# A change to a kernel

A Trainium2 kernel in raw Bass. Each change is traced through the code before it is run; then its result is given, and at the end why.

## The inputs

From the reference program:

~~~python
kernel_name = 'mk_gnn_resnorm_d4_gnn_r64_7ea0d1'
~~~

The reference program's inputs, by name, type and shape:

~~~text
x: float32 [100000, 128]
src: int32 [25000]
dst: int32 [25000]
edge_attr3_10x16: float32 [25000, 10, 16]
edge_weight: float32 [25000]
L0_gnn_W1: float32 [128, 160]
L0_gnn_b1: float32 [128]
L0_gnn_W2: float32 [128, 128]
L0_gnn_b2: float32 [128]
L1_gnn_W_self: float32 [128, 128]
L1_gnn_b_self: float32 [128]
L1_gnn_W_neigh: float32 [128, 128]
L1_gnn_b_neigh: float32 [128]
L2_gnn_w_s: float32 [128, 128]
L2_gnn_w_n: float32 [128, 128]
L3_gnn_W1: float32 [3, 128, 256]
L3_gnn_b1: float32 [256]
L3_gnn_W2: float32 [3, 256, 128]
L3_gnn_b2: float32 [128]
~~~

## The kernel

This version passes the check below. Parts that the changes do not touch are left out, as marked.

~~~python
from contextlib import ExitStack
import concourse.bass as bass
from concourse import mybir
F32 = mybir.dt.float32
F16 = mybir.dt.float16
I32 = mybir.dt.int32
U8 = mybir.dt.uint8
ALU = mybir.AluOpType
ACT = mybir.ActivationFunctionType
P = 128
NODES = 100000
EDGES = 25000
ATTR = 160
HID = 256
# ... lines 15 to 19 left out
BLOCKS = -(-NODES // 512)
# ... lines 21 to 23 left out
EPS = 1e-5
RING = 4
ALONE = 91
PARTS = 3
# ... lines 28 to 64 left out
    def less(self, k):
        return Turn(self.c - k)
    def lin(self, scale, add=0):
        return scale * self.c + add
    def inside(self, n):
        return 0 <= self.c < n
class Signal:
    def __init__(self, sem, per, turns):
        self.sem, self.per, self.start, at = sem, per, {}, 0
# ... lines 74 to 76 left out
    def value(self, p, g, back=0, k=None):
        return g.less(back).lin(self.per[p], self.start[p] + (self.per[p] if k is None else k))
    def wait(self, eng, p, g, back=0, k=None):
        if g.c >= back:
            eng.wait_ge(self.sem, self.value(p, g, back, k))
class Transfer:
    def __init__(self, sems, n, turns):
        self.sems, self.n, self.start, self.end = sems, n, {}, {}
        at = [0] * len(sems)
        for p in n:
            self.start[p] = tuple(at)
            at = [a + 16 * n[p] * len(range(j, turns[p], len(sems))) for j, a in enumerate(at)]
# ... lines 89 to 91 left out
    def wait(self, eng, p, g, back=0):
        if g.c >= back:
            g = g.less(back)
            j = g.c % len(self.sems)
            eng.wait_ge(self.sems[j], self.start[p][j] + 16 * self.n[p] * (g.c // len(self.sems) + 1))
# ... lines 97 to 102 left out
def gnn_kernel(nc, x, src, dst, attr, ew, W1, b1, W2, b2, Wself, bself, Wneigh, bneigh, ws, wn, G1, gb1, G2, gb2, out):
    ctx = ExitStack()
    with ctx:
        def sb(name, shape, dt=F32):
            return ctx.enter_context(nc.sbuf_tensor(name, shape, dt))
# ... lines 108 to 122 left out
        def block_of(t, g):
            if g.c == BLOCKS - 1:
                return t[LAST_BLOCK:NODES, :].rearrange("(p k) d -> p k d", k=4)
            return one(t[0:(BLOCKS - 1) * 512, :].rearrange("(q p k) d -> q p k d", p=P, k=4), g)
        dst_in = sb("dst_in", [P, 2, 513], I32)
        same = sb("same", [P, SLOTS], U8)
        dst_col, ew_col, lap_w, mask, winv = (sb(n, [P, TILES]) for n in ("dst_col", "ew_col", "lap_w", "mask", "winv"))
        src_g, dst_g, rows_of_src, rows_of_lap, out_row = (
            sb(n, [P, TILES], I32) for n in ("src_g", "dst_g", "rows_of_src", "rows_of_lap", "out_row"))
        look_idx = sb("look_idx", [P, TILES, 2], I32)
        looked = sb("looked", [P, TILES, 4])
        zero_i = sb("zero_i", [P, 4], I32)
        ident, center, half_center, ones, A1, wn_c, ws_sb, wn_sb, W1Ta, W2T = (
            sb(n, [P, P]) for n in ("ident", "center", "half_center", "ones", "A1", "wn_c", "ws_sb", "wn_sb", "W1Ta", "W2T"))
        W1Tb = sb("W1Tb", [33, P])
        G02, Gm1, G2x2 = (sb(n, [P, HID]) for n in ("G02", "Gm1", "G2x2"))
        V02 = sb("V02", [P, 2, P])
        V12 = sb("V12", [P, 2, HID])
        c0h, b1c, b2h, gb2_row = (sb(n, [P, P]) for n in ("c0h", "b1c", "b2h", "gb2_row"))
# ... lines 142 to 149 stand in the diff
        y3 = sb("y3", [P, 2, 4, P])
        hT = sb("hT", [P, 2, 4, P])
        rows, hb = sb("rows", [P, RING, 4, HID]), sb("hb", [P, 2, 4, HID])
        zeros = sb("zeros", [P, P])
        unused = sb("unused", [P, 4, P], mybir.dt.bfloat16)
        ssum, tmpv, negm, off3 = (sb(n, [P, 2, 4]) for n in ("ssum", "tmpv", "negm", "off3"))
        bn = sb("bn", [P, 3, 4, 6])
        mv = sb("mv", [P, 3, 2, 4, 2])
        sd, rs = sb("sd", [P, 4, 2, 4]), sb("rs", [P, 4, 2, 4])
        agg, pre_b, yTm = (sb(n, [P, 2, 4, P]) for n in ("agg", "pre_b", "yTm"))
        y1m, y3m = sb("y1m", [P, RING, 4, P]), sb("y3m", [P, 4, P])
        hTm = [sb(f"hTm{n}", [P, 2, 4, P]) for n in range(2)]
        bnm, mvm = sb("bnm", [P, 4, 6]), sb("mvm", [P, RING, 4, 2])
        sdm, rsm, offm = (sb(n, [P, RING, 4]) for n in ("sdm", "rsm", "offm"))
        G02c, gb2_col, gb1c_col = sb("G02c", [P, HID]), sb("gb2_col", [P, 1]), sb("gb1c_col", [P, 2])
        xe, oe = (sb(n, [P, RING, 4, P]) for n in ("xe", "oe"))
        agg_a, agg_b = x3, x3b
        hTs = (hT, u2)
        agg_w = x3b
        pre_in = (x3b, pre_b)
        ps = ctx.enter_context(nc.psum_tensor("ps", [P, 8, 512], F32))
        def bank(n):
# ... lines 172 to 177 stand in the diff
            return row.unsqueeze(1).to_broadcast([P, 4, row.shape[1]])
        turns = {"tgt0": QUADS, "src0": QUADS, "nodes": BLOCKS, "L1": QUADS, "L2": QUADS, "T1": QUADS,
                 "T2": QUADS, "LH": QUADS, "LA": QUADS, "LB": QUADS}
# ... lines 181 to 183 left out
        def signal(name, per):
            per = per if isinstance(per, dict) else {p: 1 for p in per.split()}
            return Signal(sem(name), per, turns)
        def transfer(name, at_once=2, **n):
            return Transfer([sem(f"{name}_{j}") for j in range(at_once)], n, turns)
        x_gathered = transfer("x_gathered", tgt0=4, src0=4)
# ... lines 190 to 192 left out
        x_in = transfer("x_in", RING, nodes=1)
# ... lines 194 to 199 left out
        out_st = transfer("out_st", tgt0=1, src0=1, nodes=1)
        oe_st = transfer("oe_st", RING, L1=1, L2=1, T1=1, T2=1, LH=1, LA=1)
        more_st = transfer("more_st", RING, src0=1, T1=1, T2=1, LH=1)
        x3_st = transfer("x3_st", src0=1)
# ... lines 204 to 210 stand in the diff
        x1_made, x1_most, rs1, x2_made, h_biased, off2 = (
            signal(n, "src0") for n in ("x1_made", "x1_most", "rs1", "x2_made", "h_biased", "off2"))
        same_made, ew_put, ws_turned, ws_taken, ws_max = (
            signal(n, "tgt0") for n in ("same_made", "ew_put", "ws_turned", "ws_taken", "ws_max"))
        weighed = signal("weighed", "L1 T1 T2 LH LA")
        carried = signal("carried", {p: 2 if p in ("tgt0", "LH") else 1 for p in AGG})
        step = signal("step", {"tgt0": 2, "L1": 1, "L2": 1, "LA": 1})
        off_e = signal("off_e", "tgt0")
        bn_e, mv_e = signal("bn_e", "tgt0 L1 L2 LA"), signal("mv_e", "tgt0 L1 L2 LA")
# ... lines 220 to 227 stand in the diff
        softplus, ln_e = signal("softplus", {"tgt0": 4}), signal("ln_e", "tgt0")
        sd_e = signal("sd_e", "tgt0 L1 L2 LA")
        turned_kept = signal("turned_kept", "L1 L2 T1")
# ... lines 231 to 238 stand in the diff
        turned = signal("turned", "L1 L2 T1 LA")
        lap_turned = signal("lap_turned", "T1")
        first_product = signal("first_product", "tgt0 T1 T2")
        product = signal("product", "tgt0 L1 L2 T2 LH")
        h_turned = signal("h_turned", {"T2": 2})
        loaded, pads, zeroed, tables_st, fixed, vstep, tstep, astep, pstep, alink, dlink, products_in, hots, counted = (
            sem(n) for n in ("loaded", "pads", "zeroed", "tables_st", "fixed", "vstep", "tstep", "astep", "pstep",
# ... lines 246 to 272 left out
        iotas = y3[:, 0].rearrange("p k d -> p (k d)").bitcast(F16)
        iota_bin, iota_lane = iotas[:, 0:BINS], iotas[:, BINS:BINS + P]
        table = rows[:].rearrange("p a k d -> p (a k d)")[:, 0:2 * BINS].rearrange("p (n c) -> p n c", c=2)
        raw_G1 = flat(x3)[:, 0:3 * HID].rearrange("p (n d) -> p n d", n=3)
        raw_G2 = flat(x3b)[:, 0:6 * P].rearrange("p (n d) -> p n d", n=6)
        raw = yTa[:].rearrange("p k d -> p (k d)")
        raw_W1, raw_W2, raw_Ws = raw[:, 0:ATTR], raw[:, ATTR:ATTR + P], raw[:, ATTR + P:ATTR + 2 * P]
        raw_Wn, Bm, BtC, bcol = (yTb[:, n, :] for n in range(4))
        spb, gcol = (yTc[:, n, :] for n in range(2))
        wide_rows = rows[:].rearrange("p a k d -> p (a k d)")
        staged, staged_f = (wide_rows[:, n * 1024:(n + 1) * 1024].rearrange("p (a j d) -> p a j d", a=4, j=2) for n in range(2))
        lists = [ps[:, 6 + a // 2, (a % 2) * TILES:(a % 2 + 1) * TILES] for a in range(4)]
# ... lines 285 to 292 stand in the diff
            def load(dst_ap, src_ap):
                sp.dma_start(dst_ap, src_ap).then_inc(loaded, 16)
            def row(v):
                return v.rearrange("(a n) -> a n", a=1)
            with nc.allow_non_contiguous_dma("edge lists with an edge per partition; columns of biases"):
                sp.wait_ge(pads, 1)
                for a, v, n in ((0, src, EDGES), (1, dst, EDGES), (2, dst[1:EDGES], EDGES - 1), (3, ew, EDGES)):
                    v = v.bitcast(F32) if a < 3 else v
                    for part, at, rows_, wide_ in ((0, 0, P, P), (1, P * P, FULL - P, P), (1, FULL * P, 1, n - FULL * P)):
                        p0 = FULL - P if rows_ == 1 else 0
                        sp.dma_start(staged[p0:p0 + rows_, a, part, 0:wide_],
# ... lines 304 to 308 left out
                load(ws_sb[:, :], ws)
# ... lines 310 to 324 left out
            sp.wait_ge(vstep, V_TABLE)
# ... lines 326 to 350 left out
            def tgt0_turn(g):
# ... lines 352 to 357 left out
                sp.dma_start(quad_of(state1, g), outb[:, g.b]).then_inc(out_st.of(g), 16)
# ... lines 359 to 364 left out
            out_st.wait_all(sp, "tgt0")
            leave(sp)
            def src0_turn(g):
                for signal_, g_, t, buf, tr in ((x1_made, g, state1, outb, out_st), (x2_made, g.less(2), state2, x3b, more_st),
                                                (x3_made, g.less(2), state3, x3, x3_st), (h_kept, g.less(4), state_h, hb, h_st)):
                    if g_.inside(QUADS):
                        signal_.wait(sp, "src0", g_)
                        if signal_ is x1_made:
                            x1_most.wait(sp, "src0", g_)
                        sp.dma_start(quad_of(t, g_, 1), buf[:, g_.b]).then_inc(tr.of(g_), 16)
            enter(sp, "src0")
            run_turns(QUADS, 4, src0_turn)
            for tr in (out_st, more_st, x3_st, h_st):
                tr.wait_all(sp, "src0")
            leave(sp)
            def x_load(g):
                if g.inside(BLOCKS):
                    y0_made.wait(sp, "nodes", g, back=RING)
                    sp.dma_start(xin[:, g.r], block_of(x, g)).then_inc(x_in.of(g), 16)
            def node_part(q):
                g, part = Turn(q // PARTS - 1), q % PARTS
                g4 = g.less(4)
                if part == 0:
                    x_load(g.less(-4))
                if part == 1 and g4.inside(BLOCKS):
                    final_made.wait(sp, "nodes", g4)
                    if g4.c == BLOCKS - 1:
                        out_st.wait(sp, "nodes", g4, back=1)
                    sp.dma_start(block_of(out, g4), outb[:, g4.b]).then_inc(out_st.of(g4), 16)
            enter(sp, "nodes")
            for c in range(3):
                x_load(Turn(c))
            for q in range(PARTS * ALONE):
# ... lines 398 to 403 left out
            def merged_pass(p, state=None, store=None):
# ... lines 405 to 444 left out
                for c in range(QUADS + TAIL[p]):
# ... lines 446 to 454 left out
                    if p == "LA" and c == LAST_TURNS:
                        out_st.wait_all(sp, "nodes")
                        y0_made.wait(sp, "nodes", Turn(BLOCKS - 1))
# ... lines 458 to 468 left out
        def _(pool):
            gp = nc.gpsimd
            gp.memset(zeros[:, :], 0.0).then_inc(pstep, 1)
            gp.memset(ident[:, :], 0.0)
            gp.memset(W1Tb[:, :], 0.0)
# ... lines 474 to 480 stand in the diff
                             pattern=[[-1, P]], channel_multiplier=1).then_inc(pstep, 1)
            gp.iota(rows_of_src[:, :], pattern=[[512, QUADS], [1, 4]], base=SLOTS, channel_multiplier=4)
            gp.iota(rows_of_lap[:, :], pattern=[[0, TILES]], base=SLOTS, channel_multiplier=1)
            gp.iota(s2_i, pattern=[[1, TILES]], base=1, channel_multiplier=0)
            gp.iota(s_i, pattern=[[0, TILES]], base=0, channel_multiplier=1)
            gp.iota(flat(u2)[:, 0:BINS].bitcast(I32), pattern=[[1, BINS]], base=0, channel_multiplier=0).then_inc(pstep, 1)
# ... lines 487 to 489 left out
            pool.wait_ge(vstep, V_COLS)
# ... lines 491 to 522 left out
            def make_y0(p, g):
                (x_in if p == "nodes" else x_gathered).wait(pool, p, g)
                y0_turned.wait(pool, p, g, back=2)
                bn0.wait(pool, p, g, back=2)
                if p == "src0":
                    x1_most.wait(pool, p, g, back=2)
                    x1_made.wait(pool, p, g, back=2)
                gp.tensor_tensor(y0[:, g.b], xin[:, g.r if p == "nodes" else g.b], all4(c0h[:, :]), ALU.add)\
                    .then_inc(y0_made.sem, 1)
            def src0_turn(g):
# ... lines 533 to 535 left out
                if g.inside(QUADS):
                    rs0.wait(pool, "src0", g)
                    out_st.wait(pool, "src0", g, back=2)
                    gp.tensor_scalar(outb[:, g.b, 3, :], y0[:, g.b, 3, :], mv[:, 0, g.b, 3, 0:1], rs[:, 0, g.b, 3:4],
                                     ALU.subtract, ALU.mult).then_inc(x1_made.sem, 1)
            def src_rows(g):
                g = g.less(-3)
                if g.inside(QUADS):
                    gather("src0", g, x, src_g, xin, g.b, P, x_gathered, [(y0_made, 2)])
            enter(pool, "src0")
            for c in range(2):
                gather("src0", Turn(c), x, src_g, xin, c, P, x_gathered, [])
            make_y0("src0", Turn(0))
            gather("src0", Turn(2), x, src_g, xin, 0, P, x_gathered, [(y0_made, 2)])
# ... lines 550 to 552 left out
                for j, c in ((n // TILES, n % TILES) for n in at):
                    gp.indirect_dma_start(out=looked[:, c, 2 * j:2 * j + 2], out_offset=None, in_=node_table,
                                          in_offset=bass.IndirectOffsetOnAxis(ap=look_idx[:, c, j:j + 1], axis=0))\
                        .then_inc(look_in[j], 16)
# ... lines 557 to 564 stand in the diff
            make_y0("nodes", Turn(0))
            for q in range(PARTS * ALONE):
                node_part(q)
                look(dealt(LOOKS_ALONE, q, PARTS * ALONE))
# ... lines 569 to 604 left out
        def _(dve):
# ... lines 606 to 649 left out
            v.drain().then_inc(vstep, 1)
# ... lines 651 to 662 left out
            def weights_alone():
# ... lines 664 to 674 left out
                v.tensor_scalar(gcol, ones[:, :], gb2_col[:, :], None, ALU.mult)
# ... lines 676 to 679 left out
            def weights_turned():
                dve.wait_ge(tstep, T_TURNED)
# ... lines 682 to 684 left out
                v.scalar_tensor_tensor(Bm, bank(6)[:, 3, :], 0.5, ident[:, :], ALU.mult, ALU.add).then_inc(vstep, 1)
            def weights_folded():
                dve.wait_ge(tstep, T_FOLDED)
                v.tensor_copy(BtC, bank(7)[:, 0, :]).then_inc(vstep, 1)
                v.tensor_copy(wn_c[:, :], bank(7)[:, 1, :])
                v.tensor_copy(b1c[:, :], bank(7)[:, 2, :])
                v.scalar_tensor_tensor(c0h[:, :], bank(7)[:, 3, :], 0.5, b2h[:, :], ALU.mult, ALU.add)
# ... lines 692 to 704 stand in the diff
                one_hot(g)
            run_turns(TILES, 0, tile_turn)
            dve.wait_ge(tstep, T_COUNTED)
# ... lines 708 to 713 left out
            v.drain().then_inc(vstep, 1)
            leave(dve)
            def dev(n, b, k):
                return rs[:, n, b, k:k + 1]
# ... lines 718 to 739 left out
            def tgt0_finish(g):
                p = "tgt0"
                product.wait(dve, p, g)
                v.scalar_tensor_tensor(y3[:, 0], bank(6), 0.5, all4(b2h[:, :]), ALU.mult, ALU.add).then_inc(step.sem, 1)
# ... lines 744 to 746 left out
                v.tensor_tensor(y1[:, g.b], y3[:, 0], xin[:, g.b], ALU.add).then_inc(step.sem, 1)
# ... lines 748 to 755 left out
            def tgt0_turn(g):
                p = "tgt0"
                g1, g2, g3 = (g.less(k) for k in (1, 2, 3))
                if g1.inside(QUADS):
                    ws_turned.wait(dve, p, g1)
                    ws_max.wait(dve, p, g1, back=1)
                    v.tensor_scalar(tmpv[:, 0, :], ps[:, 4, 0:4], 1.0, None, ALU.max).then_inc(ws_taken.sem, 1)
# ... lines 763 to 768 left out
                if g1.inside(QUADS):
                    ws_taken.wait(dve, p, g1)
                    v.reciprocal(winv[:, 4 * g1.c:4 * g1.c + 4], tmpv[:, 0, :]).then_inc(ws_max.sem, 1)
# ... lines 772 to 778 left out
            def dev(n, b, k):
                return rs[:, n, b, k:k + 1]
# ... lines 781 to 788 left out
            def src0_turn(g):
                p, n = "src0", QUADS
                g1, g2, g3 = (g.less(k) for k in (1, 2, 3))
                if g.inside(n):
                    y0_made.wait(dve, p, g)
                    stats(0, y0[:, g.b], bn0)
                    bn0.wait(dve, p, g)
                    x1_made.wait(dve, p, g, back=2)
                    aggregate(0, g.b, mv0)
                if g2.inside(n):
                    sd2.wait(dve, p, g2)
                    x3_made.wait(dve, p, g2, back=2)
                    v.reciprocal(rs[:, 2, g2.b, :], sd[:, 2, g2.b, :]).then_inc(rs2.sem, 1)
                    rs2.wait(dve, p, g2)
                    v.tensor_tensor(off3[:, g2.b, :], negm[:, g2.b, :], rs[:, 2, g2.b, :], ALU.mult).then_inc(off2.sem, 1)
                if g.inside(n):
                    sd0.wait(dve, p, g)
                    v.reciprocal(rs[:, 0, g.b, :], sd[:, 0, g.b, :]).then_inc(rs0.sem, 1)
                    rs0.wait(dve, p, g)
                    p1_made.wait(dve, p, g)
                    y1_turned.wait(dve, p, g, back=2)
                    squared.wait(dve, p, g, back=2)
# ... lines 811 to 814 left out
                    i.then_inc(y1_made.sem, 1)
                    out_st.wait(dve, p, g, back=2)
# ... lines 817 to 820 left out
                if g1.inside(n):
                    p2_made.wait(dve, p, g1)
                    y1_made.wait(dve, p, g1)
                    x3_made.wait(dve, p, g1, back=2)
                    v.scalar_tensor_tensor(u2[:, g1.b], bank(4), 0.0, y1[:, g1.b], ALU.max, ALU.add)\
                        .then_inc(u2_made.sem, 1)
                    u2_made.wait(dve, p, g1)
# ... lines 828 to 831 left out
                    v.tensor_scalar(negm[:, g1.b, :], mv[:, 1, g1.b, :, 0], -1.0, None, ALU.mult)
                    squared.wait(dve, p, g1)
                    v.scalar_tensor_tensor(tmpv[:, g1.b, :], ssum[:, g1.b, :], EPS / P, mv[:, 1, g1.b, :, 1],
                                           ALU.mult, ALU.add).then_inc(tv2.sem, 1)
                    sd1.wait(dve, p, g1)
                    v.reciprocal(rs[:, 1, g1.b, :], sd[:, 1, g1.b, :]).then_inc(rs1.sem, 1)
                if g3.inside(n):
                    h_made.wait(dve, p, g3)
                    h_st.wait(dve, p, g3, back=2)
                    v.tensor_tensor(hb[:, g3.b], wide(5), all4(gb1_row[:, :]), ALU.add).then_inc(h_biased.sem, 1)
            enter(dve, "src0")
            run_turns(QUADS, 5, src0_turn)
            leave(dve)
            def node_part(q):
                p, n = "nodes", BLOCKS
                g, part = Turn(q // PARTS - 1), q % PARTS
# ... lines 848 to 873 stand in the diff
                        stats(1, u2[:, g1.b], bn2)
                    if g3.inside(n):
                        bn3.wait(dve, p, g3)
# ... lines 877 to 879 left out
                        aggregate(1, g1.b, mv2)
                    if gn.inside(n):
                        y0_made.wait(dve, p, gn)
# ... lines 883 to 890 stand in the diff
                        bn0.wait(dve, p, gn)
                        aggregate(0, gn.b, mv0)
                    if g3.inside(n):
                        sd3.wait(dve, p, g3)
                        final_made.wait(dve, p, g3, back=2)
                        v.reciprocal(rs[:, 3, g3.b, :], sd[:, 3, g3.b, :]).then_inc(rs3.sem, 1)
                    if g1.inside(n):
                        sd2.wait(dve, p, g1)
                        v.reciprocal(rs[:, 2, g1.b, :], sd[:, 2, g1.b, :]).then_inc(rs2.sem, 1)
                    if g3.inside(n):
# ... lines 901 to 906 stand in the diff
                        for k in range(4):
                            i = v.scalar_tensor_tensor(x3[:, g1.b, k, :], u2[:, g1.b, k, :], dev(2, g1.b, k), gb2_row[:, :],
                                                       ALU.mult, ALU.add)
                        i.then_inc(x3_made.sem, 1)
                    if g2.inside(n):
                        p3_made.wait(dve, p, g2)
# ... lines 913 to 918 stand in the diff
                v.tensor_scalar(i_has, code, float(P), None, ALU.is_ge)
                link(v.tensor_scalar(i_row, code, float(P), -float(P), ALU.max, ALU.add))
                link(v.tensor_copy(i_code, i_row))
# ... lines 922 to 926 left out
                for r in (rows_of_src, rows_of_lap):
                    link(v.tensor_tensor(i_step, i_row, r[:, :], ALU.subtract))
# ... lines 929 to 945 left out
            def merged_pass(p):
# ... lines 947 to 984 left out
                def root_inverse(g):
                    sd_e.wait(dve, p, g)
                    v.reciprocal(rsm[:, g.r, :], sdm[:, g.r, :]).then_inc(rs_e.sem, 1)
# ... lines 988 to 1040 left out
        def _(act):
# ... lines 1042 to 1046 left out
            a.activation(sp_col[:, :], sp_col[:, :], ACT.Exp, scale=-1.0).then_inc(alink, 1)
            act.wait_ge(alink, 2)
            a.activation(sp_col[:, :], sp_col[:, :], ACT.Ln, scale=0.5, bias=HALF).then_inc(astep, 1)
            act.wait_ge(tstep, T_COUNTED)
# ... lines 1051 to 1053 left out
            def keep(p, g, kept, made, free, out_ap, bk):
                made.wait(act, p, g)
                for s, back in free:
                    s.wait(act, p, g, back=back)
                a.activation(out_ap, bank(bk), ACT.Copy).then_inc(kept.sem, 1)
            def root(p, g, s, made, out_ap, in_ap, bias, scale=1.0):
                made.wait(act, p, g)
                a.activation(out_ap, in_ap, ACT.Sqrt, scale=scale, bias=bias).then_inc(s.sem, 1)
            def softplus_of(g):
# ... lines 1063 to 1065 left out
                a.activation(log, made, ACT.Abs, bias=b1_col[:, :]).then_inc(softplus.sem, 1)
                a.activation(lin, made, ACT.Relu, bias=b1_col[:, :]).then_inc(softplus.sem, 1)
                softplus.wait(act, p, g, k=1)
                a.activation(log, log, ACT.Exp, scale=-1.0).then_inc(softplus.sem, 1)
                softplus.wait(act, p, g, k=3)
                a.activation(log, log, ACT.Ln, scale=0.5, bias=HALF).then_inc(softplus.sem, 1)
            def tgt0_norm(g):
                off_e.wait(act, "tgt0", g)
                out_st.wait(act, "tgt0", g, back=2)
                for k in range(4):
                    i = a.activation(outb[:, g.b, k, :], y1[:, g.b, k, :], ACT.Identity, bias=off3[:, g.b, k:k + 1],
                                     scale=rs[:, 0, g.b, k:k + 1])
                i.then_inc(out_made.sem, 1)
            def tgt0_root(g):
                mv_e.wait(act, "tgt0", g)
                a.activation(sd[:, 0, g.b, :], mv[:, 0, g.b, :, 1], ACT.Ln, bias=EPS4).then_inc(ln_e.sem, 1)
                ln_e.wait(act, "tgt0", g)
                a.activation(rs[:, 0, g.b, :], sd[:, 0, g.b, :], ACT.Exp, scale=-0.5).then_inc(sd_e.sem, 1)
# ... lines 1084 to 1091 left out
            def src0_turn(g):
                p, n = "src0", QUADS
                g1, g2, g3, g4 = (g.less(k) for k in (1, 2, 3, 4))
# ... lines 1095 to 1109 left out
                if g1.inside(n):
                    squares(p, g1)
                    squared.wait(act, p, g1)
                    a.activation(sd[:, 1, g1.b, :], ssum[:, g1.b, :], ACT.Sqrt, scale=1.0 / P, bias=EPS1).then_inc(sd1.sem, 1)
                if g2.inside(n):
                    off2.wait(act, p, g2)
                    x3_turned.wait(act, p, g2, back=2)
                    x3_st.wait(act, p, g2, back=2)
                    for k in range(4):
                        i = a.activation(x3[:, g2.b, k, :], u2[:, g2.b, k, :], ACT.Identity, bias=off3[:, g2.b, k:k + 1],
                                         scale=rs[:, 2, g2.b, k:k + 1])
                    i.then_inc(x3_made.sem, 1)
                if g4.inside(n):
                    h_biased.wait(act, p, g4)
                    a.activation(hb[:, g4.b], hb[:, g4.b], ACT.Relu).then_inc(h_kept.sem, 1)
            def squares(p, g):
                y1_made.wait(act, p, g)
                tv2.wait(act, p, g, back=2)
                squared.wait(act, p, g, back=1)
                for k in range(4):
                    i = a.activation(unused[:, k, :], y1[:, g.b, k, :], ACT.Square, accum_out=ssum[:, g.b, k:k + 1])
                i.then_inc(squared.sem, 1)
            enter(act, "src0")
            run_turns(QUADS, 5, src0_turn)
            leave(act)
            def node_part(q):
                p, n = "nodes", BLOCKS
                g, part = Turn(q // PARTS - 1), q % PARTS
# ... lines 1138 to 1146 stand in the diff
                            i = a.activation(outb[:, g4.b, k, :], y3[:, g4.b, k, :], ACT.Identity,
                                             bias=off3[:, g4.b, k:k + 1], scale=rs[:, 3, g4.b, k:k + 1])
                        i.then_inc(final_made.sem, 1)
                if part == 1:
                    if g2.inside(n):
                        p3_made.wait(act, p, g2, back=1)
                        for j in range(2):
# ... lines 1154 to 1171 stand in the diff
            leave(act)
            def merged_pass(p, weight=None):
                width = HID if p == "LH" else P
                def weigh(g):
# ... lines 1176 to 1178 left out
                    for k in range(4):
                        c = 4 * g.c + k
                        i = a.activation(rows[:, g.r, k, 0:width], rows[:, g.r, k, 0:width], ACT.Copy, scale=weight[:, c:c + 1])
                    i.then_inc(weighed.sem, 1)
                def scaled(g):
                    oe_st.wait(act, p, g, back=RING)
                    (rs_e if p == "L1" else off_m).wait(act, p, g)
                    for k in range(4):
                        if p == "L1":
                            i = a.activation(oe[:, g.r, k, :], y1m[:, g.r, k, :], ACT.Copy, scale=rsm[:, g.r, k:k + 1])
                        else:
                            i = a.activation(oe[:, g.r, k, :], y1m[:, g.r, k, :], ACT.Identity,
                                             bias=offm[:, g.r, k:k + 1], scale=rsm[:, g.r, k:k + 1])
# ... lines 1192 to 1204 left out
                def turn(g):
# ... lines 1206 to 1222 left out
                    if p == "T2" and g1.inside(QUADS):
                        pre_added.wait(act, p, g1)
                        a.activation(flat(hTm[g1.b]), flat(hTm[g1.b]), ACT.Relu).then_inc(unfolded.sem, 1)
# ... lines 1226 to 1248 left out
        def _(pe):
# ... lines 1250 to 1266 left out
            pe.wait_ge(vstep, V_COLS)
            def turn_weights():
                pe.wait_ge(loaded, 16 * LOADS)
                t.transpose(bank(6)[:, 0, :], raw_W1[:, 0:P], ident[:, :])
                t.transpose(ps[0:32, 6, P:2 * P], raw_W1[:, P:ATTR], ident[:, :])
                t.transpose(bank(6)[:, 2, :], raw_W2, ident[:, :])
                t.transpose(bank(6)[:, 3, :], raw_Ws, ident[:, :]).then_inc(tstep, 1)
            def fold_weights():
                pe.wait_ge(vstep, V_WEIGHTS)
                t.matmul(bank(7)[:, 0, :], Bm, center[:, :], start=True, stop=True)
                t.matmul(bank(7)[:, 1, :], raw_Wn, half_center[:, :], start=True, stop=True)
                t.matmul(bank(7)[:, 2, :], bcol, half_center[:, :], start=True, stop=True)
                t.matmul(bank(7)[:, 3, :], spb, W2T[:, :], start=True, stop=True).then_inc(tstep, 1)
            def fold_last():
                pe.wait_ge(vstep, V_BTC)
                t.matmul(bank(6)[:, 0, :], BtC, center[:, :], start=True, stop=True)
                t.matmul(ps[:, 6, P:P + HID], center[:, :], G02[:, :], start=True, stop=True).then_inc(tstep, 1)
# ... lines 1284 to 1292 stand in the diff
                    weights_at[g.c]()
            run_turns(TILES, 0, tile_turn)
            t.drain().then_inc(tstep, 1)
            leave(pe)
            def turn4(p, g, s, source, bk):
                for k in range(4):
                    i = t.transpose(bank(bk)[:, k, :], source[:, k, :], ident[:, :])
                i.then_inc(s.sem, 1)
# ... lines 1301 to 1343 left out
            def products(s, g, bk, lhs, w):
                for k in range(4):
                    i = t.matmul(bank(bk)[:, k, :], lhs[:, k, :], w[:, :], start=True, stop=True)
                i.then_inc(s.sem, 1)
            def src0_turn(g):
                p, n = "src0", QUADS
                g1, g3 = g.less(1), g.less(3)
                if g.inside(n):
                    y0_made.wait(pe, p, g)
                    y0T_kept.wait(pe, p, g, back=1)
                    turn4(p, g, y0_turned, y0[:, g.b], 0)
                if g1.inside(n):
                    y1_made.wait(pe, p, g1)
                    y1T_kept.wait(pe, p, g1, back=1)
                    turn4(p, g1, y1_turned, y1[:, g1.b], 1)
                if g3.inside(n):
                    x3_made.wait(pe, p, g3)
                    x3T_kept.wait(pe, p, g3, back=1)
                    turn4(p, g3, x3_turned, x3[:, g3.b], 2)
                if g.inside(n):
                    y0T_kept.wait(pe, p, g)
                    y1_made.wait(pe, p, g, back=1)
                    products(p1_made, g, 3, yTa, A1)
                if g1.inside(n):
                    y1T_kept.wait(pe, p, g1)
                    u2_made.wait(pe, p, g1, back=1)
                    products(p2_made, g1, 4, yTb, ws_sb)
                if g3.inside(n):
                    x3T_kept.wait(pe, p, g3)
                    h_biased.wait(pe, p, g3, back=1)
                    for k in range(4):
                        i = t.matmul(wide(5)[:, k, :], yTc[:, k, :], G02[:, :], start=True, stop=True)
                    i.then_inc(h_made.sem, 1)
            enter(pe, "src0")
            run_turns(QUADS, 5, src0_turn)
            leave(pe)
            def node_part(q):
                p, n = "nodes", BLOCKS
                g, part = Turn(q // PARTS - 1), q % PARTS
# ... lines 1383 to 1437 stand in the diff
            leave(pe)
            def merged_pass(p):
                def sums(g):
# ... lines 1441 to 1444 left out
                    for k in range(4):
                        i = t.transpose(bank(SUMS)[:, k, :], rows[:, g.r, k, 0:P], ident[:, :])
                        if p == "LH":
                            i = t.transpose(bank(TURNED)[:, k, :], rows[:, g.r, k, P:HID], ident[:, :])
# ... lines 1449 to 1573 left out
~~~

## The check

Each version is built for the chip and then run in the instruction-level simulator with its race detector on. The run must end, and the outputs must be finite and agree with the reference within bounds. A version can fail by a data race, a semaphore race, a deadlock, NaN or inf, wrong values, a read of memory that it has not written, or a refusal by the build. The simulator fills memory that was never written with NaN and refuses most reads of bytes that still belong to an earlier tile.

## Change 1, to the kernel above

~~~diff
--- before.py
+++ after.py
@@ -142,8 +142,10 @@
         gb1_row = sb("gb1_row", [P, HID])
         gb1_col = sb("gb1_col", [P, 2])
         b1_col, bs_col, bn_col, sp_col = (sb(n, [P, 1]) for n in ("b1_col", "bs_col", "bn_col", "sp_col"))
-        consts = sb("consts", [P, 4])
-        EPS4, EPS1, EPS2, HALF = (consts[:, n:n + 1] for n in range(4))
+        consts = sb("consts", [P, 5])
+        EPS4, EPS1, EPS2, HALF, EPS3 = (consts[:, n:n + 1] for n in range(5))
+        W12 = sb("W12", [P, HID])
+        lift = sb("lift", [P, 2, 4])
         y0, y1, u2, x3, x3b, outb = (sb(n, [P, 2, 4, P]) for n in ("y0", "y1", "u2", "x3", "x3b", "outb"))
         xin = sb("xin", [P, RING, 4, P])
         yTa, yTb, yTc = (sb(n, [P, 4, P]) for n in ("yTa", "yTb", "yTc"))
@@ -172,6 +174,8 @@
             return ps[:, n, :].rearrange("p (k d) -> p k d", k=4)
         def wide(n):
             return ps[:, n:n + 2, :].rearrange("p n (k d) -> p (n k) d", d=HID)
+        def both(g):
+            return wide(3 if g.c < ALONE - 1 else 5)
         FIRST = (5, 7)
         SUMS, LEFT, RIGHT, TURNED = 1, 2, 3, 7
         def all4(row):
@@ -204,7 +208,9 @@
         h_st = transfer("h_st", src0=1)
         y0_made = signal("y0_made", "src0 nodes")
         x3_made = signal("x3_made", "src0 nodes")
-        bn0, mv0, rs0, y1_made = (signal(n, "src0 nodes") for n in ("bn0", "mv0", "rs0", "y1_made"))
+        bn0, mv0 = (signal(n, "src0 nodes") for n in ("bn0", "mv0"))
+        rs0, y1_made = (signal(n, "src0") for n in ("rs0", "y1_made"))
+        y0_lifted, lift_made = signal("y0_lifted", "nodes"), signal("lift_made", "nodes")
         u2_made, bn2, mv2, tv2, rs2 = (signal(n, "src0 nodes") for n in ("u2_made", "bn2", "mv2", "tv2", "rs2"))
         y3_made, bn3, mv3, rs3, off3_made = (
             signal(n, "nodes") for n in ("y3_made", "bn3", "mv3", "rs3", "off3_made"))
@@ -220,8 +226,9 @@
         rs_e, off_m = signal("rs_e", "L1 L2 LA"), signal("off_m", "L2 LA")
         out_made, final_made = signal("out_made", "tgt0 L1 L2 LH LA"), signal("final_made", "nodes")
         pre_added, state_biased = signal("pre_added", "T2"), signal("state_biased", "T2")
-        y0T_kept, sd0, y1T_kept, squared, x3T_kept, sd2 = (
-            signal(n, "src0 nodes") for n in ("y0T_kept", "sd0", "y1T_kept", "squared", "x3T_kept", "sd2"))
+        y0T_kept, sd0, squared, x3T_kept, sd2 = (
+            signal(n, "src0 nodes") for n in ("y0T_kept", "sd0", "squared", "x3T_kept", "sd2"))
+        y1T_kept, relu_kept, var_kept = signal("y1T_kept", "src0"), signal("relu_kept", "nodes"), signal("var_kept", "nodes")
         sd1, h_kept = signal("sd1", "src0"), signal("h_kept", {"src0": 1, "T2": 2})
         sd3 = signal("sd3", "nodes")
         hidden, unfolded = signal("hidden", {"nodes": 2}), signal("unfolded", "T2")
@@ -231,8 +238,8 @@
         u_kept, own_kept = signal("u_kept", "LH"), signal("own_kept", "L1")
         lap_kept, pre_kept = signal("lap_kept", "T1"), signal("pre_kept", "T1")
         near_kept = signal("near_kept", "T2")
-        y0_turned, p1_made, y1_turned, p2_made, x3_turned = (
-            signal(n, "src0 nodes") for n in ("y0_turned", "p1_made", "y1_turned", "p2_made", "x3_turned"))
+        y0_turned, p1_made, x3_turned = (signal(n, "src0 nodes") for n in ("y0_turned", "p1_made", "x3_turned"))
+        y1_turned, p2_made = (signal(n, "src0") for n in ("y1_turned", "p2_made"))
         h_made = signal("h_made", {"src0": 1, "nodes": 2})
         p3_made = signal("p3_made", "nodes")
         summed = signal("summed", {p: 1 for p in AGG})
@@ -285,8 +292,8 @@
         LOADS, EDGE_LOADS = 16, 12
         COUNTED = [c for c in range(TILES) if c % 3 == 0]
         PUT = [c for c in range(TILES) if c % 3 != 0]
-        V_COLS, V_WEIGHTS, V_BTC, V_CENTERED, V_TABLE = 1, 2, 3, 4, 5
-        T_TURNED, T_FOLDED, T_A1, T_BIAS, T_COUNTED = 1, 2, 3, 4, 5
+        V_COLS, V_WEIGHTS, V_BTC, V_CENTERED, V_BIASED, V_TABLE = 1, 2, 3, 4, 5, 6
+        T_TURNED, T_FOLDED, T_A1, T_BIAS, T_TWICE, T_COUNTED = 1, 2, 3, 4, 5, 6
         block = ctx.enter_context(nc.Block())
         @block.sync
         def _(sp):
@@ -474,7 +481,7 @@
             gp.memset(zero_i[:, :], 0)
             gp.memset(put_back, 0.0)
             gp.memset(ones[:, :], 1.0).then_inc(pstep, 1)
-            for n, v in enumerate((EPS / 4, EPS, EPS * EPS, 0.5)):
+            for n, v in enumerate((EPS / 4, EPS, EPS * EPS, 0.5, EPS * EPS * EPS / 4)):
                 gp.memset(consts[:, n:n + 1], v)
             pool.wait_ge(pstep, 2)
             gp.affine_select(out=ident[:, :], in_=ident[:, :], compare_op=ALU.not_equal, fill=1.0, base=0,
@@ -557,8 +564,10 @@
             def node_part(q):
                 g, part = Turn(q // PARTS - 1), q % PARTS
                 alone = q < PARTS * ALONE
-                if part == (2 if alone else 1) and g.less(-2).inside(BLOCKS):
-                    if alone and g.less(2).inside(BLOCKS):
+                if not alone and part == 0 and g.c >= ALONE and g.less(-1).inside(BLOCKS):
+                    make_y0("nodes", g.less(-1))
+                if alone and part == 2 and g.less(-2).inside(BLOCKS):
+                    if g.less(2).inside(BLOCKS):
                         y3_made.wait(pool, "nodes", g.less(2))
                     make_y0("nodes", g.less(-2))
             enter(pool, "nodes")
@@ -692,13 +701,19 @@
             def weights_last():
                 dve.wait_ge(tstep, T_A1)
                 v.tensor_copy(A1[:, :], bank(6)[:, 0, :])
+                v.scalar_tensor_tensor(W12[:, 0:P], b1c[:, :], 1.0 / P, bank(6)[:, 0, :], ALU.mult, ALU.add)
                 v.tensor_copy(G02c[:, :], ps[:, 6, P:P + HID]).then_inc(vstep, 1)
             def weights_bias():
                 dve.wait_ge(tstep, T_BIAS)
                 for j in range(2):
                     v.scalar_tensor_tensor(gb1c_col[:, j:j + 1], ps[:, 7, j * P:j * P + 1], -1.0, gb1_col[:, j:j + 1],
                                            ALU.mult, ALU.add)
-            weights_at = {64: weights_alone, 68: weights_turned, 76: weights_folded, 84: weights_last, 92: weights_bias}
+                v.tensor_copy(bcol, bank(7)[:, 2, :]).then_inc(vstep, 1)
+            def weights_twice():
+                dve.wait_ge(tstep, T_TWICE)
+                v.tensor_copy(W12[:, P:HID], bank(7)[:, 3, :])
+            weights_at = {64: weights_alone, 68: weights_turned, 76: weights_folded, 84: weights_last, 92: weights_bias,
+                          100: weights_twice}
             def tile_turn(g):
                 if g.c in weights_at:
                     weights_at[g.c]()
@@ -848,26 +863,15 @@
                 gn, g1, g2, g3 = (g.less(k) for k in (-1, 1, 2, 3))
                 shared = q >= PARTS * ALONE
                 if part == 0:
-                    if g.inside(n):
-                        sd0.wait(dve, p, g)
-                        v.reciprocal(rs[:, 0, g.b, :], sd[:, 0, g.b, :]).then_inc(rs0.sem, 1)
+                    if shared and g.inside(n) and g.c >= ALONE:
+                        lift_rows(g)
                     if g3.inside(n):
                         y3_made.wait(dve, p, g3)
                         stats(2, y3[:, g3.b], bn3)
                     if g1.inside(n):
-                        p2_made.wait(dve, p, g1)
-                        y1_made.wait(dve, p, g1)
-                        v.scalar_tensor_tensor(u2[:, g1.b], bank(4), 0.0, y1[:, g1.b], ALU.max, ALU.add)\
+                        relu_kept.wait(dve, p, g1)
+                        v.tensor_tensor(u2[:, g1.b], both(g1)[:, :, 0:P], y1[:, g1.b], ALU.add)\
                             .then_inc(u2_made.sem, 1)
-                    if g.inside(n):
-                        rs0.wait(dve, p, g)
-                        p1_made.wait(dve, p, g)
-                        y1_turned.wait(dve, p, g, back=2)
-                        squared.wait(dve, p, g, back=2)
-                        for k in range(4):
-                            i = v.scalar_tensor_tensor(y1[:, g.b, k, :], bank(6 if shared else 3)[:, k, :], dev(0, g.b, k),
-                                                       b1c[:, :], ALU.mult, ALU.add)
-                        i.then_inc(y1_made.sem, 1)
                 if part == 1:
                     if g1.inside(n):
                         u2_made.wait(dve, p, g1)
@@ -883,8 +887,11 @@
                         stats(0, y0[:, gn.b], bn0)
                     if g1.inside(n):
                         mv2.wait(dve, p, g1)
+                        v.scalar_tensor_tensor(negm[:, g1.b, :], mv[:, 0, g1.b, :, 1], EPS * EPS, mv[:, 1, g1.b, :, 1],
+                                               ALU.mult, ALU.add).then_inc(var_kept.sem, 1)
+                        var_kept.wait(dve, p, g1)
                         squared.wait(dve, p, g1)
-                        v.scalar_tensor_tensor(tmpv[:, g1.b, :], ssum[:, g1.b, :], EPS / P, mv[:, 1, g1.b, :, 1],
+                        v.scalar_tensor_tensor(tmpv[:, g1.b, :], ssum[:, g1.b, :], EPS / P, negm[:, g1.b, :],
                                                ALU.mult, ALU.add).then_inc(tv2.sem, 1)
                 if part == 2:
                     if gn.inside(n):
@@ -901,6 +908,8 @@
                         rs3.wait(dve, p, g3)
                         v.scalar_tensor_tensor(off3[:, g3.b, :], mv[:, 2, g3.b, :, 0], -1.0, rs[:, 3, g3.b, :],
                                                ALU.mult, ALU.mult).then_inc(off3_made.sem, 1)
+                    if not shared and gn.inside(n):
+                        lift_rows(gn)
                     if g1.inside(n):
                         rs2.wait(dve, p, g1)
                         x3_turned.wait(dve, p, g1, back=2)
@@ -913,6 +922,13 @@
                         x3_made.wait(dve, p, g2)
                         final_made.wait(dve, p, g2, back=2)
                         v.tensor_tensor(y3[:, g2.b], bank(4 if shared else 7), x3[:, g2.b], ALU.add).then_inc(y3_made.sem, 1)
+            def lift_rows(g):
+                p = "nodes"
+                sd0.wait(dve, p, g)
+                v.tensor_tensor(lift[:, g.b, :], sd[:, 0, g.b, :], mv[:, 0, g.b, :, 0], ALU.subtract).then_inc(lift_made.sem, 1)
+                lift_made.wait(dve, p, g)
+                v.tensor_tensor(y0[:, g.b], y0[:, g.b], lift[:, g.b, :].unsqueeze(2).to_broadcast([P, 4, P]), ALU.add)\
+                    .then_inc(y0_lifted.sem, 1)
             def index_rows():
                 code = looked[:, :, 0]
                 dve.wait_ge(look_in[0], 16 * TILES)
@@ -1138,9 +1154,13 @@
                 gn, g1, g2, g3, g4 = (g.less(k) for k in (-1, 1, 2, 3, 4))
                 shared = q >= PARTS * ALONE
                 if part == 0:
+                    if not shared and g.inside(n):
+                        keep(p, g, y0T_kept, y0_turned, [(p1_made, 1)], yTa[:, :, :], 0)
                     if g2.inside(n):
                         keep(p, g2, x3T_kept, x3_turned, [(h_made, 1)], yTc[:, :, :], 0 if shared else 2)
-                    if g4.inside(n):
+                    if shared and g1.inside(n) and g1.c >= ALONE - 1:
+                        relu_and_squares(g1)
+                    if not shared and g4.inside(n):
                         off3_made.wait(act, p, g4)
                         out_st.wait(act, p, g4, back=2)
                         for k in range(4):
@@ -1154,18 +1174,35 @@
                             h_made.wait(act, p, g2, k=j + 1)
                             a.activation(hT[:, j], bank(5 + j), ACT.Relu, bias=gb1c_col[:, j:j + 1])\
                                 .then_inc(hidden.sem, 1)
-                    if gn.inside(n):
-                        keep(p, gn, y0T_kept, y0_turned, [(p1_made, 1)], yTa[:, :, :], 0)
+                    if g.inside(n):
+                        if shared:
+                            keep(p, g, y0T_kept, y0_turned, [(p1_made, 1)], yTa[:, :, :], 0)
+                    if shared and g4.inside(n):
+                        off3_made.wait(act, p, g4)
+                        out_st.wait(act, p, g4, back=2)
+                        for k in range(4):
+                            i = a.activation(outb[:, g4.b, k, :], y3[:, g4.b, k, :], ACT.Identity,
+                                             bias=off3[:, g4.b, k:k + 1], scale=rs[:, 3, g4.b, k:k + 1])
+                        i.then_inc(final_made.sem, 1)
                 if part == 2:
                     if g3.inside(n):
                         root(p, g3, sd3, mv3, sd[:, 3, g3.b, :], mv[:, 2, g3.b, :, 1], EPS1)
                     if g1.inside(n):
-                        root(p, g1, sd2, tv2, sd[:, 2, g1.b, :], tmpv[:, g1.b, :], EPS2)
-                    if g.inside(n):
-                        keep(p, g, y1T_kept, y1_turned, [(p2_made, 1)], yTb[:, :, :], 0 if shared else 1)
-                        squares(p, g)
+                        root(p, g1, sd2, tv2, sd[:, 2, g1.b, :], tmpv[:, g1.b, :], EPS3)
                     if gn.inside(n):
                         root(p, gn, sd0, mv0, sd[:, 0, gn.b, :], mv[:, 0, gn.b, :, 1], EPS4)
+                    if not shared and g.inside(n):
+                        relu_and_squares(g)
+            def relu_and_squares(g):
+                p = "nodes"
+                p1_made.wait(act, p, g)
+                u2_made.wait(act, p, g, back=2)
+                a.activation(y1[:, g.b], both(g)[:, :, P:HID], ACT.Relu).then_inc(relu_kept.sem, 1)
+                tv2.wait(act, p, g, back=2)
+                squared.wait(act, p, g, back=1)
+                for k in range(4):
+                    i = a.activation(unused[:, k, :], both(g)[:, k, 0:P], ACT.Square, accum_out=ssum[:, g.b, k:k + 1])
+                i.then_inc(squared.sem, 1)
             enter(act, "nodes")
             for q in range(PARTS * ALONE):
                 node_part(q)
@@ -1284,9 +1321,12 @@
             def fold_bias():
                 pe.wait_ge(vstep, V_CENTERED)
                 for j in range(2):
-                    i = t.matmul(bank(7)[:, j, :], G02c[:, j * P:(j + 1) * P], gcol, start=True, stop=True)
-                i.then_inc(tstep, 1)
-            weights_at = {64: turn_weights, 72: fold_weights, 80: fold_last, 88: fold_bias}
+                    t.matmul(bank(7)[:, j, :], G02c[:, j * P:(j + 1) * P], gcol, start=True, stop=True)
+                t.transpose(bank(7)[:, 2, :], W12[:, 0:P], ident[:, :]).then_inc(tstep, 1)
+            def fold_twice():
+                pe.wait_ge(vstep, V_BIASED)
+                t.matmul(bank(7)[:, 3, :], bcol, ws_sb[:, :], start=True, stop=True).then_inc(tstep, 1)
+            weights_at = {64: turn_weights, 72: fold_weights, 80: fold_last, 88: fold_bias, 96: fold_twice}
             def tile_turn(g):
                 count_tile(g)
                 if g.c in weights_at:
@@ -1383,55 +1423,55 @@
                 gn, g1, g2, g3 = (g.less(k) for k in (-1, 1, 2, 3))
                 shared = q >= PARTS * ALONE
                 if part == 0:
-                    if g1.inside(n):
-                        y1T_kept.wait(pe, p, g1)
-                        u2_made.wait(pe, p, g1, back=1)
-                        if shared and g3.inside(n):
-                            y3_made.wait(pe, p, g3)
-                        products(p2_made, g1, 4, yTb, ws_sb)
-                    if g.inside(n):
-                        y0T_kept.wait(pe, p, g)
+                    if shared and g1.inside(n) and g1.c >= ALONE - 1:
+                        both_products(g1, g3)
+                    if not shared and g.inside(n):
+                        y0_lifted.wait(pe, p, g)
+                        y0T_kept.wait(pe, p, g, back=1)
+                        turn4(p, g, y0_turned, y0[:, g.b], 0)
                     if g2.inside(n):
                         x3_made.wait(pe, p, g2)
                         x3T_kept.wait(pe, p, g2, back=1)
+                        if shared and g1.inside(n):
+                            y0T_kept.wait(pe, p, g1)
                         turn4(p, g2, x3_turned, x3[:, g2.b], 0 if shared else 2)
-                    if g.inside(n):
-                        if shared and g3.inside(n):
-                            hidden.wait(pe, p, g3)
-                        y1_made.wait(pe, p, g, back=1)
-                        products(p1_made, g, 6 if shared else 3, yTa, A1)
                 if part == 1:
                     if g2.inside(n):
                         x3T_kept.wait(pe, p, g2)
                         hidden.wait(pe, p, g2, back=1)
+                        if shared and g1.inside(n):
+                            u2_made.wait(pe, p, g1)
+                            squared.wait(pe, p, g1)
                         for j in range(2):
-                            if shared and j == 1 and g.inside(n):
-                                y1_made.wait(pe, p, g)
                             t.matmul(ps[:, 5 + j, :], G02c[:, j * P:(j + 1) * P], yTc[:].rearrange("p k d -> p (k d)"),
                                      start=True, stop=True).then_inc(h_made.sem, 1)
-                    if gn.inside(n):
-                        y0_made.wait(pe, p, gn)
-                        y0T_kept.wait(pe, p, gn, back=1)
-                        turn4(p, gn, y0_turned, y0[:, gn.b], 0)
+                    if not shared and g.inside(n):
+                        both_products(g, g3)
+                    if shared and g.inside(n):
+                        y0_lifted.wait(pe, p, g)
+                        if g2.inside(n):
+                            x3T_kept.wait(pe, p, g2)
+                        y0T_kept.wait(pe, p, g, back=1)
+                        turn4(p, g, y0_turned, y0[:, g.b], 0)
                 if part == 2:
-                    if g.inside(n):
-                        y1_made.wait(pe, p, g)
-                        y1T_kept.wait(pe, p, g, back=1)
-                        if shared and gn.inside(n):
-                            y0T_kept.wait(pe, p, gn)
-                        if shared and g2.inside(n):
-                            x3T_kept.wait(pe, p, g2)
-                        turn4(p, g, y1_turned, y1[:, g.b], 0 if shared else 1)
                     if g2.inside(n):
                         hidden.wait(pe, p, g2)
                         y3_made.wait(pe, p, g2, back=1)
-                        if shared and g1.inside(n):
-                            u2_made.wait(pe, p, g1)
                         for k in range(4):
                             for j in range(2):
                                 i = t.matmul(bank(4 if shared else 7)[:, k, :], hT[:, j, k, :], V02[:, j, :],
                                              start=j == 0, stop=j == 1)
                         i.then_inc(p3_made.sem, 1)
+            def both_products(g, g_hidden):
+                p = "nodes"
+                y0T_kept.wait(pe, p, g)
+                if g.c >= ALONE - 1 and g_hidden.inside(BLOCKS):
+                    hidden.wait(pe, p, g_hidden)
+                u2_made.wait(pe, p, g, back=1)
+                squared.wait(pe, p, g, back=1)
+                for k in range(4):
+                    i = t.matmul(both(g)[:, k, :], yTa[:, k, :], W12[:, :], start=True, stop=True)
+                i.then_inc(p1_made.sem, 1)
             enter(pe, "nodes")
             for q in range(PARTS * ALONE):
                 node_part(q)
~~~

### Trace

1. The hunks in order, without judgement.
 - `consts` grows to five columns. `W12` [P,256] and `lift` [P,2,4] are new.
 - `both(g)` names banks 3-4 below g=90 and banks 5-6 from g=90.
 - `y0_lifted`, `lift_made`, `relu_kept` and `var_kept` are new. `rs0`, `y1_made`, `y1T_kept`, `y1_turned` and `p2_made` lose "nodes".
 - `V_BIASED` and `T_TWICE` are inserted, and `T_COUNTED` and `V_TABLE` become 6.
 - Pool fills EPS3 and moves the shared `make_y0` to part 0.
 - DVE builds `W12`, lifts `y0`, and forms `u2` from PSUM plus `y1`.
 - ACT applies Relu and Square to `both`, and shared `final_made` moves to part 1.
 - PE transposes lifted `y0` and makes one 256-wide product.

2. Is the algebra kept? `A1` is BtC.T times `center`, centred on both sides, so a constant added to a row of `y0` leaves `y0 A1` unchanged. The lifted row has mean sd, and `b1c * 1/P` in every row of W12 adds sd*b1c. The product is therefore sd times the old y1.
The second half is W12 @ ws: `t.matmul(bank(7)[:, 3, :], bcol, ws_sb[:, :]` with `bcol` = W12 transposed. Relu without a bias commutes with sd > 0.
The last variance must scale by sd² = var0 + EPS/4. `EPS * EPS` times var0 plus EPS³/4 replaces EPS², and `ssum` already carries sd². The values agree.

3. Setup counts. `vstep` goes columns 1, turned 2, BtC 3, G02c 4, bcol 5, drain 6. `tstep` goes 64→1, 72→2, 80→3, 88→4, 96→5, drain→6. Both match the constants.
PE reads W12 after V_CENTERED, on the later `G02c` copy of the FIFO DVE. Bank 7 block 3 is rewritten at 96 after V_BIASED, past the old `c0h` read. `bcol` is overwritten after T_BIAS, past its product at 72.
`b1c`, written at 76, is read on DVE at 84. The Trainium skill says (VectorE) that the DRAIN does not make a same-engine read-after-write safe. T_A1 depends on V_BTC, which precedes the copy. The lines of `count_tile` and `one_hot` that could carry a later DVE completion to PE tile 80 are left out. They lie in DVE tiles 76 to 80 and involve `hots`; nothing printed shows a fault.

4. `y0` in the alone part. At q=0, g=-1, DVE takes stats of block 0, waits `bn0`, aggregates, waits `sd0`, then lifts in place after `lift_made`. PE waits `y0_lifted` at g=0. Pool overwrites a slot only after `y0_turned` two back, which follows that block's lift.
`mv[:,0]` of g1 shares its slot with gn. Its read into `negm` is awaited through `var_kept` in part 1, before `aggregate(0, gn.b)` in part 2. This closes.

5. Handover. The last alone turn is g=89: Pool makes y0(91), DVE lifts 90, PE makes product 89. At shared g=90, `g.c >= ALONE` is false for both Pool and lift, and part 1 transposes y0(90). At g=91 Pool makes 92, DVE lifts 91, and PE makes product 90 in banks 5-6. No block is skipped or doubled. With 196 blocks, product 195 comes at g=196 and final 195 at g=199 part 1, where SP already waits for it.

6. Banks when shared. `both_products(g1, g3)` waits `hidden` of g3, the last reader of banks 5-6. The h products in part 1 wait both `u2_made` and `squared` of g1. Bank 0 alternates: the x3 transpose waits `y0T_kept` of g1, and the y0 transpose waits `x3T_kept` of g2.
At g=90, p3(88) goes to bank 4, still holding product 89, but the same `u2_made` and `squared` waits in part 1 precede it.
Bank 3 also holds product 89 until `u2` at g=90, and RIGHT is 3. The merged pass's first write there is left out. PE passes the g=90 wait in its second shared part, and no printed line shows an earlier RIGHT write.

7. Deadlock? Alone part 2: ACT runs sd3, sd2, sd0, then relu(g). DVE needs sd0 before its lift, and PE's next part needs that lift and DVE's `x3_made`. Product g needs `u2_made` and `squared` of g-1, both earlier.
Shared part 0 runs PE product → x3 transpose → ACT keep → relu → DVE u2, with no back edge. A same-part wait of DVE on ACT already existed in part 2 (`sd3`), so the kind of edge is not new. Pool at g waits `y0_turned(g-1)`, made one turn earlier.

8. Does `u2` conflict with the squares? ACT increments `relu_kept`, then reads `both(g)[:, k, 0:P]` four times. DVE waits only `relu_kept.wait(dve, p, g1)` and reads `both(g1)[:, :, 0:P]`, the same banks. Nothing orders these two reads.
The Trainium skill (PSUM) states that ScalarE and VectorE reads of one bank and quadrant collide on the chip, reads against reads included. As memory accesses they are read against read: neither changes a byte, so there is no data race in the ordinary sense. Whether the simulator's detector counts such a pair as a bank conflict is not shown. Every pair with a write is ordered: the next product waits both `u2_made` and `squared`. This stays an open risk.

9. Operands. `u2` takes one PSUM and one SBUF input. Each matmul writes 256 columns inside one bank. `y1` is rewritten only after `u2_made` two back, and `ssum` after `tv2` two back. The SBUF growth is about 1 KiB; the total cannot be formed.

10. Weighing. Algebra, counts, handover and all write orders close. The riskiest access is the unordered ACT/DVE read pair of step 8, a bank conflict if the detector treats reads that way. The product writes over those banks are closed by `squared.wait(pe, p, g, back=1)` beside `u2_made.wait(pe, p, g, back=1)`. The forecast is a narrow pass, with a bank conflict as the main alternative.

Verdict before the run: it passes the check (chance of passing: 60 in 100).

### Result

The version failed with a data race.

~~~text
PsumBankConflict: PSUM bank conflict (core 0): DVE READ(ps) and the earlier Activation READ(ps) both use PSUM bank 3, partitions 0-31, and nothing orders them: the earlier instruction is Activation instruction #1432 and engine DVE is only synchronized with Activation instructions through #1430.
Prior Instruction I-36000 : ACT Activation out=[dt.bfloat16@unused_set+128:[[512, 128], [1, 128]], dt.float32@ssum_set+1:[[8, 128], [1, 1]]] in=[dt.float32@ps_set+1792:[[4096, 128], [1, 128]], 0, 1, 0] func=ActivationFunctionType.Square 
Current Instruction I-17248 : DVE TensorTensor wait:S[relu_kept]>=1 out=[dt.float32@u2_set:[[1024, 128], [1, 512]]] in=[dt.float32@ps_set+1536:[[4096, 128], [256, 4], [1, 128]], dt.float32@y1_set:[[1024, 128], [1, 512]]] op=AluOpType.add  update:S[u2_made]++1
~~~

## Trying a fix

Step 8 found this pair. The message's DVE instruction waits only `S[relu_kept]>=1` and reads ps bank 3, while Activation instruction #1432, a Square, reads that bank; DVE is synchronized through #1430. The repair makes `u2` also wait `squared` of `g1`, alone and shared.

~~~diff
--- before.py
+++ after.py
@@ -871,4 +871,5 @@
                     if g1.inside(n):
                         relu_kept.wait(dve, p, g1)
+                        squared.wait(dve, p, g1)
                         v.tensor_tensor(u2[:, g1.b], both(g1)[:, :, 0:P], y1[:, g1.b], ALU.add)\
                             .then_inc(u2_made.sem, 1)
~~~

All four Squares of `g1` now finish before DVE reads either bank, in both phases. No cycle appears: `relu_and_squares` needs the product, `u2_made` two back, `tv2` two back and `squared` one back, all earlier than this `u2`. No semaphore or count is added. The remaining risk is the handover, where DVE reads bank 3 for block 89 while the left-out merged lines may write RIGHT. That and other faults hidden by this early stop leave a moderately confident pass. Chance of passing: 76 in 100.

The patched version passed the check.

The run confirms that the wait on `squared` removes the conflict and that nothing later in the check fails; the patched version was not run on a chip. The patch cures the fault. It gives up the overlap of the Squares with `u2`, and leaves the later `squared.wait(dve, p, g1)` in part 1 redundant. The forecast's worry about RIGHT at the handover was a guess at left-out lines; the check reported no fault there.

## Why change 1 failed

The deciding rule is the one that the Trainium skill gives for PSUM: two engines may not be in one bank and quadrant at once, reads against reads included.

In the nodes pass before the change, `squares(p, g)` read `y1` in SBUF and only DVE read `bank(4)`, so the pair did not exist.

On a chip, overlapping accesses would raise `PSUM_COLLISION` and mostly return wrong data to the readers (not run).

The trace in hindsight. Step 8 found the exact pair and quoted the rule, then turned it into an open risk: "Whether the simulator's detector counts such a pair as a bank conflict is not shown." Step 10 then forecast "a narrow pass".

The sentence about the detector was true: the check's list names a data race and no PSUM bank conflict. But the quoted rule counts read against read, and that rule was the only printed evidence on the point. "Neither changes a byte" is the SBUF notion of a race, which does not fit two engines in one PSUM bank and quadrant. The pair is unordered from the first block on, so it was the likeliest fault and should have led the forecast rather than stand as a risk beside it.

The setup values, the handover at 90 and the product's waits hold. Step 4's "At q=0" is a slip: for g=-1 the stats of block 0 run in part 1 (q=1), and the aggregate and the lift in part 2 (q=2); the order it gives still holds. Step 3's `b1c` concern on DVE stayed unresolved. The patched version keeps those lines, and its run shows no fault there.

To carry over. When a change lets two engines use one PSUM bank and quadrant, check that every pair of their accesses there is ordered, directly or through other waits, reads against reads included. An increment on the first of several readers does not cover the later ones.
